# A change to a kernel

A Trainium2 kernel in raw Bass. Each change is traced through the code before it is run; then its result is given, and at the end why.

## The inputs

From the reference program:

~~~python
kernel_name = 'mk_vit_tower_d1_tok_img512_r4_1c4fde'
~~~

The reference program's inputs, by name, type and shape:

~~~text
x: float32 [8, 512, 64, 2]
L0_tok_w1: float32 [64, 8]
L0_tok_w2: float32 [64, 8]
L0_tok_w3: float32 [64, 64]
L0_tok_w4: float32 [64, 8]
L0_tok_w5: float32 [64, 8]
L0_tok_w6: float32 [64, 64]
L0_tok_w7: float32 [64, 8]
L0_tok_w8: float32 [64, 8]
L0_tok_w9: float32 [64, 64]
L0_tok_w10: float32 [64, 8]
L0_tok_w11: float32 [64, 8]
L0_tok_w12: float32 [64, 64]
L0_tok_alpha: float32 [1]
L0_tok_gamma: float32 [1]
L0_attn_norm_g: float32 [128]
L0_attn_norm_b: float32 [128]
L0_attn_W_in: float32 [256, 128]
L0_attn_W_res: float32 [256, 256]
L0_attn_A: float32 [256]
L0_attn_W_B: float32 [256, 128]
L0_attn_w_delta: float32 [128]
L0_attn_b_delta: float32 []
L0_attn_ro_g: float32 [256]
L0_attn_ro_b: float32 [256]
L0_attn_W_ro: float32 [128, 256]
L0_attn_b_ro: float32 [128]
L0_attn_W_gate: float32 [128, 128]
L0_attn_b_gate: float32 [128]
L0_ffn_Wa: float32 [3, 160, 160]
L0_ffn_ba: float32 [3, 160]
L0_ffn_Ws: float32 [3, 160, 160]
L0_ffn_bs: float32 [3, 160]
~~~

## The kernel

This version passes the check below. Parts that the changes do not touch are left out, as marked.

~~~python
from contextlib import ExitStack
import numpy as np
import concourse.bass as bass
from concourse import mybir
F32 = mybir.dt.float32
F16 = mybir.dt.float16
BF16 = mybir.dt.bfloat16
I32 = mybir.dt.int32
ALU = mybir.AluOpType
ACT = mybir.ActivationFunctionType
AX_X = mybir.AxisListType.X
B, L, C = 8, 512, 64
D = C // 8
P = 128
NA = 4
NQ = L // P
NT = NQ * B
H = 256
NH = H // P
# ... lines 20 to 22 left out
AHEAD = 9
# ... lines 24 to 33 left out
REGIONS = 4
# ... lines 35 to 41 left out
def build(nc, x, w_wall, w_mats, w_rows, out):
    ctx = ExitStack()
    with ctx:
# ... lines 45 to 78 left out
        early = ys[:, :, :].rearrange("p n t -> p (n t)")
        x_t = early[:, 0:B * L].rearrange("p (b l) -> p b l", b=B)
        wall_sq = early[:, B * L:B * L + 512]
        rounded = early[:, B * L + 512:B * L + 1024].bitcast(F16).rearrange("p (i l) -> p i l", i=2)
        res_abs = early[:, B * L + 1024:B * L + 1536]
# ... lines 84 to 121 left out
        h_all = sb("h_all", [P, NT, P])
        gate_all = sb("gate_all", [P, NT, P])
        xn = sb("xn", [P, B, 1 + L])
        xd = sb("xd", [P, 2 * P * B])
        z_all = sb("z_all", [P, NT])
# ... lines 127 to 136 left out
        delta = sb("delta", [P, NT])
        sp_tmp = sb("sp_tmp", [P, 3, NT])
# ... lines 139 to 152 left out
        PS = ctx.enter_context(nc.psum_tensor("PS", [P, 8, 512], F32))
        PRE = [PS[:, i, :].rearrange("p (r m t b) -> p r m t b", r=REGIONS, m=NH, b=B) for i in range(2)]
        X = [PS[:, 2 + a, :] for a in range(NA)]
        TURNED16 = X[0].bitcast(F16)[:, 0:P]
        OUT = PS[:, 6, 0:NA * PV].rearrange("p (a w) -> p a w", a=NA)
        SPARE = PS[:, 6, NA * PV:512]
        MISC = PS[:, 7, :]
        SPREAD = MISC[:, 288:292]
        KEPT = MISC[:, 512 - P:512]
# ... lines 162 to 201 left out
        prob_ready = sem("prob_ready")
# ... lines 203 to 222 left out
        xd_ready = sem("xd_ready")
# ... lines 224 to 228 left out
        sigma_ready = sem("sigma_ready")
# ... lines 230 to 246 left out
        gate_scaled = sem("gate_scaled")
        r_diff_ready = sem("r_diff_ready")
        r_blend = sem("r_blend")
        r_base_ready = sem("r_base_ready")
        h2_ready = sem("h2_ready")
        ln_stat_a = sem("ln_stat_a")
        ln_stats = sem("ln_stats")
        ln_var_ready = sem("ln_var_ready")
        ln_pow_ready = sem("ln_pow_ready")
        ln_dev_ready = sem("ln_dev_ready")
        r_out = sem("r_out")
        out_done = sem("out_done")
        halves_moved = sem("halves_moved")
        sigma_third = sem("sigma_third")
        sigma_last = sem("sigma_last")
        sp_first = sem("sp_first")
        ssm_halved = sem("ssm_halved")
        sp_first_ready = sem("sp_first_ready")
        FREE, TWO_FREE, FOUR_FREE, EIGHT_FREE, ROWS_FREE = 1, 2, 4, 8, NH * B
        start_free = (r_dev_ready, ln_stats)
        start_two_free = (ln_dev_ready, readout_scaled, r_gelu, h2_ready)
        def tile_q(j):
            return j // B
        def tiles_at(work, p, newest):
            for lag in range(3):
                j = newest - lag
                if 0 <= j < NT:
                    work(p + STEPS * lag, j)
# ... lines 275 to 280 stand in the diff
        FIRST_READ = FIRST_DECAY + 1
        LAGS = 5
        IN_SCAN = (BODIES - FIRST_READ) * 4
        FULL = NT - B
        SPLIT = NT - B + B // 2
        HALF = P // 2
        THIRD = HALF // 2
        FED_EARLY = STEPS - 4
        assert IN_SCAN == SPLIT
        def h_of(j):
            return h_all[:, j, :] if j < FULL else h_last[:, j - FULL, :]
        def gate_of(j):
            return gate_all[:, j, :] if j < FULL else gate_last[:, j - FULL, :]
        sums_last = [one[:, FULL:NT, :] for one in (h_all, gate_all)]
        def last_quarter(j):
            pair, late = (j - FULL) % (B // 2), (j - FULL) // (B // 2)
            return pair * 2 * P + late * P
        def fed_for(j):
            return (j // 4 if j < FULL else 2 * (NQ - 1) + (j - FULL) // 2 if j < SPLIT else 2 * NQ - 1) * 8 + 8
        def body_readouts(readout, t, i):
            n = (i - FIRST_READ) * 4 + t // 4
            active = range(LAGS) if not isinstance(i, int) else range(min(LAGS, n + 1))
            readout(t % 4, n, (t // 4) % 2, active)
        def rest_of_readouts(readout):
            for n in range(IN_SCAN, NT + LAGS - 1):
                for u in range(4):
                    readout(u, n, n % 2, range(max(0, n - NT + 1), LAGS), alone=True)
        def read_banks(n, e):
# ... lines 309 to 315 left out
        def _(sp):
# ... lines 317 to 320 left out
            sp.wait_ge(h_ready, NT)
            for half in range(2):
                for side in range(2):
                    rows_to, rows_from = (slice(n * HALF, n * HALF + HALF) for n in (side, half))
                    sp.dma_start(h_last[rows_to, half * B // 2:half * B // 2 + B // 2, :],
                                 h_all[rows_from, FULL + side:NT:2, :]).then_inc(halves_moved, 16)
            sp.wait_ge(gate_scaled, NT)
            for half in range(2):
                for side in range(2):
                    rows_to, rows_from = (slice(n * HALF, n * HALF + HALF) for n in (side, half))
                    sp.dma_start(gate_last[rows_to, half * B // 2:half * B // 2 + B // 2, :],
                                 gate_all[rows_from, FULL + side:NT:2, :]).then_inc(halves_moved, 16)
# ... lines 333 to 335 left out
            for j in range(FULL, NT):
# ... lines 337 to 342 left out
            sp.wait_ge(out_done, 16 * (NT + B))
        @block.gpsimd
        def _(pool):
# ... lines 346 to 352 left out
            pool.sem_inc(sigma_ready, ROWS_FREE)
# ... lines 354 to 364 left out
            pool.wait_ge(rows_cleared, 1)
            g.memset(shift_rows[:, :].rearrange("p (a r) -> p a r", a=NA)[:, :, STACK - 1:STACK], SHIFT_UP)
            g.memset(minus_one[:, :], -1.0)
            g.memset(xn[:, :, 0:1], 0.0)
            g.memset(keep_row[:, :], KEEP)
            g.memset(r_eps[:, 0:1], H * EPS / LEAK ** 2)
            g.memset(r_eps[:, 1:2], H * EPS)
            g.memset(ro_pair[:, :, P:P + 1], -1.0 / H)
            g.memset(values[:, :, :, C:PV], 1.0).then_inc(const_ready, 1)
            def root(first, last, n):
                pool.wait_ge(sc_step, n)
                g.tensor_tensor(s_two[:, first:last], s_col[:, first:last], minus_half[:, :].to_broadcast([P, last - first]), ALU.pow
                                ).then_inc(sc_root, 1)
            def low_part(j, a):
                pool.wait_ge(prob_ready, j * NA + a + 1)
                if j > 0:
                    pool.wait_ge(pv_done, (j - 1) * NA + a + 1)
                g.tensor_tensor(prob_lo[:, a, :], prob[:, a, :], prob_hi[:, a, :], ALU.subtract).then_inc(prob_lo_ready, 1)
            def norm_root(j):
                pool.wait_ge(stat_ready, j + 1)
                small_j = small[:, j % 2, :]
                g.tensor_tensor(small_j[:, 2:4], small_j[:, 0:2], minus_half[:, :].to_broadcast([P, 2]), ALU.pow).then_inc(norm_ready, 1)
            def gate_scale(j):
                pool.wait_ge(norm_ready, j + 1)
                if j > 1:
                    pool.wait_ge(gate_raw, j - 1)
                small_j = small[:, j % 2, :]
                g.tensor_scalar(small_j[:, 4:5], small_j[:, 0:1], small_j[:, 2:3], small_j[:, 3:4], ALU.mult, ALU.mult
# ... lines 393 to 402 stand in the diff
                pool.wait_ge(mix_made, 1)
                pool.wait_ge(scaled, 2)
                for b in range(B):
                    last = g.tensor_scalar(mix_s[:, b, :], mix[:, :], inv_s[:, b:b + 1], None, ALU.mult)
                last.then_inc(mix_ready, 1)
            root(0, 1, 1)
            pool.wait_ge(rows_loaded, 16)
            g.memset(mix[:, 1:2], 1.0)
            g.memset(mix[:, 3:4], 1.0)
            g.tensor_copy(mix[:, 0:1], alpha_col)
            g.tensor_copy(mix[:, 2:3], gamma_col).then_inc(mix_made, 1)
            root(1, B, 2)
            mixes()
            for j in range(AHEAD - 1):
                for a in range(NA):
                    low_part(j, a)
                norm_root(j)
                gate_scale(j)
            for i in range(FIRST_DECAY):
                for p in range(STEPS):
                    tiles_at(work, p, i + AHEAD)
            def readout(u, n, e, active, alone=False):
                def blend_ends(j):
                    now = h_of(j)
                    if j == FULL:
                        pool.wait_ge(halves_moved, 16 * 8)
                    pool.wait_ge(r_diff_ready, j + 1)
                    g.tensor_tensor(r_diff, r_diff, gate_of(j), ALU.mult
# ... lines 431 to 467 left out
            pool.wait_ge(h_ready, NT)
            pool.wait_ge(gate_scaled, NT)
# ... lines 470 to 477 left out
        def _(act):
# ... lines 479 to 503 left out
                act.reg_load(e_of[b], e_col[0:1, b:b + 1].bitcast(I32))
            def weights_of(j, a):
                if a == 0:
                    act.wait_ge(turned_ready, j + 1)
                if j > 0:
                    act.wait_ge(prob_lo_ready, (j - 1) * NA + a + 1)
                a_.activation(prob[:, a, :], X[a], ACT.Exp, scale=e_of[j % B])
            def high_part(j, a):
                if j > 0:
                    act.wait_ge(pv_done, (j - 1) * NA + a + 1)
                a_.activation(prob_hi[:, a, :], X[a], ACT.Exp, scale=e_of[j % B]).then_inc(prob_ready, 1)
            def heads(j):
                act.wait_ge(coef_ready, j + 1)
                for k in range(2):
                    last = a_.activation(o_mul[:, k, :], OUT[:, 2 * k, 0:C], ACT.Copy, scale=coef[:, 2 * k:2 * k + 1])
                last.then_inc(o_ready, 1)
            def gate_tanh(j):
                act.wait_ge(gate_raw, j + 1)
                a_.activation(gate_all[:, j, :], gate_pre[:, :], ACT.Tanh, scale=0.5).then_inc(gate_ready, 1)
            def gate_half(j):
                act.wait_ge(gate_ready, j + 1)
                a_.activation(gate_all[:, j, :], gate_all[:, j, :], ACT.Identity, scale=0.5, bias=half_col[:, :]).then_inc(gate_scaled, 1)
            def work(p, j):
                a = of_a(p, 8, 2)
                if a is not None:
                    weights_of(j, a)
                a = of_a(p, 9, 2)
                if a is not None:
# ... lines 532 to 540 stand in the diff
                pre = PRE[t % 2][:, r, :, t // 2, :]
                a_.activation(y16[:, :].rearrange("p (m b) -> p m b", m=NH), pre, ACT.Tanh, scale=back).then_inc(y16_ready, 1)
                a_.activation(ys[:, :, bass.ds(i * STEPS + (1 + t), 1)].rearrange("p (m b) o -> p m (b o)", m=NH), pre,
                              ACT.Tanh, scale=back).then_inc(acted, 1)
                a_.activation(kp[:, :].rearrange("p (m b) -> p m b", m=NH), pre, ACT.Copy, scale=keep_scale
                              ).then_inc(kp_ready, 1)
            for b in range(5):
                square(b)
            evacuate(0, 0)
            evacuate(0, 1)
            for b in range(5, B):
                square(b)
            take_scale(0)
            evacuate(0, 2)
            evacuate(0, 3)
            for j in range(AHEAD - 1):
                weights_of(j, 0)
                weights_of(j, 1)
                high_part(j, 0)
                if j == 0:
                    evacuate(1, 0)
                high_part(j, 1)
                if j == 0:
                    evacuate(1, 1)
                weights_of(j, 2)
                if j + 1 < B:
                    evacuate(j + 1, 2)
                high_part(j, 2)
# ... lines 569 to 580 left out
            for p in range(8, STEPS):
                work(p, AHEAD - 1)
                if p == 13:
                    gate_tanh(AHEAD - 2)
# ... lines 585 to 589 left out
            for i in range(FIRST_DECAY):
                for t in range(STEPS):
                    scan(t, i, i % REGIONS)
                    if t == 5 and i < AHEAD - 1:
# ... lines 594 to 597 left out
                    tiles_at(work, t, i + AHEAD)
# ... lines 599 to 637 left out
            a_.activation(sp_tmp[:, 0, FULL:NT], sp_tmp[:, 0, FULL:NT], ACT.Exp, scale=-1.0).then_inc(sp_ready, 1)
            act.wait_ge(pv_done, NA * NT)
            for t in range(STEPS):
                scan(t, FIRST_DECAY, FIRST_DECAY % REGIONS)
# ... lines 642 to 644 left out
            for i in range(FIRST_READ, BODIES):
                for t in range(STEPS):
                    scan(t, i, i % REGIONS)
# ... lines 648 to 654 left out
        def _(dve):
# ... lines 656 to 671 left out
            def wall_norms():
# ... lines 673 to 679 left out
                seq(v.reduce_max(col_max[:, :], X[0], AX_X))
# ... lines 681 to 694 left out
                seq(v.tensor_scalar(up[:, at], s_two[:, at], SHIFT / SHIFT_UP, UP_MAX, ALU.mult, ALU.min))
                seq(v.tensor_scalar(up[:, at], up[:, at], pat[:, 3:4], None, ALU.mult))
                v.scalar_tensor_tensor(k_bias[:, at], up[:, at], -1.0, shift_pat[:, :].to_broadcast([P, size]), ALU.mult, ALU.add)
                v.scalar_tensor_tensor(e_col[:, at], inv_s[:, at], float(D) ** -0.5, inv_s[:, at], ALU.mult, ALU.mult
                                       ).then_inc(scaled, 1)
            def stack(b, k):
                n_ = b * 4 + k
                dve.wait_ge(rounded_ready, n_ + 1)
                if k < 2:
                    out_, exact = (q_stack, k_stack)[k][:, b, :], pick_s[:, k, b:b + 1]
                    v.scalar_tensor_tensor(out_, PS[:, n_ % 2, :], exact, rounded[:, k, :], ALU.mult, ALU.subtract).then_inc(stacked, 1)
                else:
                    vals = values[:, b * NQ + 2 * (k - 2):b * NQ + 2 * (k - 2) + 2, :, :].rearrange("p n a w -> p (n a) w")
                    v.scalar_tensor_tensor(vals[:, :, PV:VW], PS[:, n_ % 2, :].rearrange("p (a c) -> p a c", c=C), s_col[:, b:b + 1],
                                           vals[:, :, 0:C], ALU.mult, ALU.subtract).then_inc(stacked, 1)
            def in_magnitudes():
                seq(v.tensor_scalar(ro_tmp[:, :], in_raw, -1.0, None, ALU.mult))
                seq(v.tensor_tensor(ro_tmp[:, :], ro_tmp[:, :], in_raw, ALU.max))
            def row_bounds():
                v.tensor_tensor(gate_t[:, P:P + 1], cols[:, 0:1], cols[:, 2:3], ALU.mult)
                v.reduce_max(setup[:, 17:18], ro_tmp[:, :], AX_X)
                seq(v.tensor_scalar(setup[:, 20:22], cols[:, 0:2], -1.0, None, ALU.mult))
                seq(v.tensor_tensor(setup[:, 20:22], setup[:, 20:22], cols[:, 0:2], ALU.max))
                v.scalar_tensor_tensor(setup[:, 18:19], setup[:, 20:21], NORM_MAX, setup[:, 21:22], ALU.mult, ALU.add
                                       ).then_inc(bounds_ready, 1)
                v.tensor_tensor(setup[:, 11:12], cols[:, 1:2], cols[:, 2:3], ALU.mult).then_inc(cvec_ready, 1)
            def all_bounds():
                dve.wait_ge(bounds_turned, 1)
# ... lines 723 to 736 stand in the diff
                for m in range(NH):
                    last = v.tensor_scalar(ro_s[:, m, :], ro_raw[:, m, :], ro_g_cols[:, m:m + 1], float(H) ** 0.5, ALU.mult, ALU.mult)
                last.then_inc(ro_scaled, 1)
            def first_states():
                v.memset(y16[:, :], 0.0).then_inc(y16_ready, 1)
                v.memset(y_lo[:, :], 0.0).then_inc(lo_ready, 1)
                v.memset(kp[:, :], 0.0).then_inc(kp_ready, 1)
                v.memset(kp_lo[:, :], 0.0).then_inc(kp_lo_ready, 1)
            def place_keep():
                dve.wait_ge(const_ready, 3)
                v.tensor_copy(KEPT, keep_row[:, :]).then_inc(keep_placed, 1)
            def take_bounds():
                dve.wait_ge(bounds_spread, 1)
                dve.wait_ge(rows_loaded, 16)
                v.tensor_tensor(setup[:, 12:13], SPREAD[:, 3:4], b_delta_col, ALU.add)
                v.tensor_copy(setup[:, 19:22], SPREAD[:, 0:3]).then_inc(bounds_taken, 1)
            def reach_of_sum():
                dve.wait_ge(bounds_taken, 1)
                seq(v.tensor_tensor(setup[:, 22:23], setup[:, 20:21], setup[:, 21:22], ALU.mult))
                seq(v.scalar_tensor_tensor(setup[:, 22:23], setup[:, 22:23], P / H, setup[:, 19:20], ALU.mult, ALU.add))
                seq(v.tensor_scalar(setup[:, 22:23], setup[:, 22:23], 2.0 ** -100, None, ALU.max))
            def powers_of_two():
                seq(v.scalar_tensor_tensor(setup[:, 4:5], setup[:, 22:23], 2.0 ** -12, setup[:, 19:20], ALU.mult, ALU.max))
                for one in (setup[:, 4:5], setup[:, 22:23]):
                    seq(v.tensor_scalar(one.bitcast(I32), one.bitcast(I32), 0x7F800000, None, ALU.bitwise_and))
            def inverse_powers():
                v.reciprocal(setup[:, 5:6], setup[:, 4:5])
# ... lines 764 to 791 left out
            def top_of(j, a):
                dve.wait_ge(scored, j * NA + a + 1)
                v.reduce_max(top[:, a:a + 1], X[a], AX_X).then_inc(top_ready, 1)
# ... lines 795 to 816 left out
            def low_part(j, a):
                dve.wait_ge(prob_ready, j * NA + a + 1)
# ... lines 819 to 850 left out
                b, q = j % B, j // B
                v.tensor_scalar(xn[:, b, 1 + q * P:1 + q * P + P], MISC[:, 0:P], cols[:, 0:1], cols[:, 1:2], ALU.mult, ALU.add).then_inc(xn_ready, 1)
            def difference(j):
                b, q = j % B, j // B
                now, last = (xn[:, b, 1 + q * P - back:1 + q * P - back + P] for back in range(2))
                dst = xd[:, :].rearrange("p (q t b) -> p q t b", q=2, b=B)
                dve.wait_ge(xn_ready, j + 1)
                v.scalar_tensor_tensor(dst[:, q % 2, :, b], last, -KEEP, now, ALU.mult, ALU.add).then_inc(xd_ready, 1)
            def gate_in(j):
                dve.wait_ge(gated, j + 1)
                dve.wait_ge(gscale_ready, j + 1)
                if j > 0:
                    dve.wait_ge(gate_ready, j)
                v.tensor_copy(z_all[:, j:j + 1], MISC[:, P:P + 1])
                v.scalar_tensor_tensor(gate_pre[:, :], MISC[:, 0:P], small[:, j % 2, 4:5], b_gate_row, ALU.mult, ALU.add
                                       ).then_inc(gate_raw, 1)
            def work(p, j):
                a = of_a(p, 1, 1)
                if a is not None:
                    top_of(j, a)
                if p == 5:
                    shift(j)
                    shift_rest(j)
                if p == 21:
                    sums_inverse(j)
                    coefficients(j)
                if p == 6:
                    queries(j)
# ... lines 879 to 894 stand in the diff
                n = i * STEPS + (t + 1)
                dve.wait_ge(acted, n)
                v.tensor_tensor(y_lo[:, :], ys[:, :, bass.ds(i * STEPS + (1 + t), 1)].rearrange("p n o -> p (n o)"), y16[:, :],
                                ALU.subtract).then_inc(lo_ready, 1)
                dve.wait_ge(kp_ready, n + 1)
                if i < FIRST_DECAY:
                    v.tensor_tensor(kp_lo[:, :].rearrange("p (m b) -> p m b", m=NH), kp[:, :].rearrange("p (m b) -> p m b", m=NH), kp_hi,
                                    ALU.subtract).then_inc(kp_lo_ready, 1)
                else:
                    v.scalar_tensor_tensor(kp_lo[:, :].rearrange("p (m b) -> p m b", m=NH), PRE[t % 2][:, r, :, t // 2, :], setup[:, 24:25],
                                           kp_hi, ALU.mult, ALU.subtract
                                           ).then_inc(kp_lo_ready, 1)
            def softplus_step(k, cols, step, exp_ready):
                z, small_exp, ratio, square, series = z_all[:, cols], sp_tmp[:, 0, cols], sp_tmp[:, 0, cols], sp_tmp[:, 1, cols], sp_tmp[:, 2, cols]
                if k == 4:
                    dve.wait_ge(exp_ready, 1)
                elif k > 0:
                    dve.wait_ge(step, 1 if k == 2 else 2 if k == 3 else k)
                if k == 0:
                    one = v.tensor_scalar(z, z, setup[:, 12:13], None, ALU.add)
                elif k == 1:
                    one = v.tensor_scalar(square, z, -1.0, None, ALU.mult)
                elif k == 2:
                    one = v.tensor_scalar(delta[:, cols], z, 0.0, None, ALU.max)
                elif k == 3:
                    one = v.tensor_tensor(small_exp, z, square, ALU.max)
                elif k == 4:
                    one = v.tensor_scalar(square, small_exp, 2.0, None, ALU.add)
                elif k == 5:
                    one = v.reciprocal(square, square)
                elif k == 6:
                    one = v.tensor_tensor(ratio, small_exp, square, ALU.mult)
                elif k == 7:
                    one = v.tensor_tensor(square, ratio, ratio, ALU.mult)
                elif k == 8:
                    one = v.tensor_scalar(series, square, 1.0 / 15, None, ALU.mult)
                elif k < 15:
                    one = v.scalar_tensor_tensor(series, series, 1.0 / (2 * (15 - k) + 1), square, ALU.add, ALU.mult)
                elif k == 15:
                    one = v.scalar_tensor_tensor(series, series, 1.0, ratio, ALU.add, ALU.mult)
                else:
                    one = v.scalar_tensor_tensor(delta[:, cols], series, 2.0, delta[:, cols], ALU.mult, ALU.add)
                one.then_inc(step, 1)
            def softplus_first(t, i):
                def steps(first, last):
                    for k in range(first, last):
                        softplus_step(k, slice(0, FULL), sp_first, sp_first_ready)
                if (t, i) == (5, 16):
# ... lines 943 to 949 stand in the diff
                    for k in range(first, last):
                        softplus_step(k, slice(FULL, NT), sp_step, sp_ready)
                if (t, i) == (14, FIRST_DECAY - 1):
                    dve.wait_ge(gate_raw, NT)
                    steps(0, 4)
                if (t, i) == (15, FIRST_DECAY - 1):
                    steps(4, 7)
                if i == FIRST_DECAY and t < 3:
                    steps(7 + 3 * t, 10 + 3 * t)
                if (t, i) == (3, FIRST_DECAY):
                    steps(16, 17)
            def sigma_row(m, j, at, size, done, keep=keep_row):
                col = tile_q(j) * P + at
                row = ys[:, bass.ds(m * B + j % B, 1), bass.ds(col + 1, size)].rearrange("p o n -> p (o n)")
                v.tensor_tensor_scan(row, keep[:, 0:size], row, ys[:, bass.ds(m * B + j % B, 1), bass.ds(col, 1)]
                                     .rearrange("p o n -> p (o n)"), ALU.mult, ALU.add).then_inc(done, 1)
            def sigma(t, i):
                def rows_of(j, m, keep):
# ... lines 968 to 975 stand in the diff
                if FIRST_READ <= i < FIRST_READ + 5 and t in late:
                    n = 1 + 3 * (i - FIRST_READ) + late.index(t)
                    rows_of(STEPS + n // NH, n % NH, keep_row)
                if i == BODIES - 4 and t == 7:
                    dve.wait_ge(halves_moved, 16 * 8)
                if i in (BODIES - 4, BODIES - 3) and t in (7, 14):
                    half(2 * (i - BODIES + 4) + (t - 7) // 7)
                if i == BODIES - 2 and t % 4 > 1:
                    half(4 + t // 4 * 2 + t % 4 - 2)
                if i == BODIES - 1 and t in (2, 3, 6, 7):
                    half(12 + (2, 3, 6, 7).index(t))
                if i == BODIES - 1 and t in (0, 1, 4, 5):
                    third((0, 1, 4, 5).index(t))
                if i == BODIES - 1 and t >= 8:
                    third(4 + t - 8)
                    if t >= 12:
                        third(t)
            def last_sums(n, at, size, done):
                m, b = n % NH, n // NH
                dst = sums_last[m].rearrange("p (h k) (s n) -> p h k s n", h=2, s=2)[:, :, b // 2, b % 2, :]
                raw = ys[:, m * B + b, L - P:1 + L]
                first = raw[:, 0:1] if at == 0 else dst[:, (at - 1) // HALF, (at - 1) % HALF:(at - 1) % HALF + 1]
                v.tensor_tensor_scan(dst[:, at // HALF, at % HALF:at % HALF + size], keep_row[:, 0:size], raw[:, 1 + at:1 + at + size], first,
                                     ALU.mult, ALU.add).then_inc(done, 1)
            def half(n):
                dve.wait_ge(sigma_ready, (FULL - B + n // NH) * NH + NH + ROWS_FREE)
                last_sums(n, 0, HALF, sigma_half)
            def third(n):
# ... lines 1004 to 1028 left out
            for j in range(AHEAD - 1):
# ... lines 1030 to 1074 left out
            hat(AHEAD - 2)
            hat_copy(AHEAD - 2)
            normed(AHEAD - 2)
            difference(AHEAD - 2)
            readout_weights()
            gate_in(AHEAD - 2)
            for a in range(NA - 1):
                low_part(AHEAD - 1, a)
            for i in range(FIRST_DECAY):
                for t in range(STEPS):
                    scan(t, i, i % REGIONS)
                    sigma(t, i)
                    input_rows(t, i)
                    tiles_at(work, t, i + AHEAD)
# ... lines 1089 to 1101 left out
            def feed(s, c):
                if s > 0:
                    recur(s - 1, c)
                elif not (isinstance(c, int) and c == 0):
# ... lines 1106 to 1128 left out
            def blend(j, e):
# ... lines 1130 to 1135 left out
                dve.wait_ge(gate_scaled, NT)
# ... lines 1137 to 1164 left out
            dve.wait_ge(pv_done, NA * NT)
            v.memset(ssm[:, :, 0, :].rearrange("p m (b n) -> p m b n", b=B)[:, :, :, P - 1:P], 0.0).then_inc(ssm_zeroed, 1)
            dve.wait_ge(ssm_zeroed, 1)
            for t in range(STEPS):
                scan(t, FIRST_DECAY, FIRST_DECAY % REGIONS)
                sigma(t, FIRST_DECAY)
                softplus(t, FIRST_DECAY)
# ... lines 1172 to 1174 left out
            for i in range(FIRST_READ, BODIES):
                for t in range(STEPS):
                    scan(t, i, i % REGIONS)
# ... lines 1178 to 1186 left out
                    elif t % 2 == 1 and f < 8 * 2 * NQ:
# ... lines 1188 to 1191 left out
        def _(pe):
# ... lines 1193 to 1228 left out
            def score(j, a):
# ... lines 1230 to 1232 left out
                if j > 0:
                    pe.wait_ge(prob_ready, (j - 1) * NA + a + 1)
                t_.matmul(X[a], q_stack[rows(a), b, q * P:q * P + P], k_stack[rows(a), b, :], start=True, stop=True
# ... lines 1236 to 1239 left out
            def turn_scores(j):
                b = j % B
                pe.wait_ge(q_ready, j + 1)
                for k in range(NQ):
                    for a in range(NA):
                        last = t_.matmul(X[a][:, k * P:k * P + P], k_stack[rows(a), b, k * P:k * P + P], q_tile[rows(a), :],
                                         start=k == 0, stop=k == NQ - 1, skip_group_check=True)
                last.then_inc(turned_ready, 1)
            def weigh_high(j, a):
                b = j % B
                pe.wait_ge(prob_ready, j * NA + a + 1)
                if j > 0 and a == 0:
                    pe.wait_ge(h_ready, j)
                if j < B:
                    pe.wait_ge(stacked, b * 4 + 4)
                for k in range(NQ):
                    lhs, vals = prob_hi[:, a, k * P:k * P + P], values[:, b * NQ + k, a, :]
                    t_.matmul(OUT[:, a, :], lhs, vals[:, 0:PV], start=a == 0 and k == 0, stop=False, skip_group_check=True)
                    t_.matmul(OUT[:, a, 0:C], lhs, vals[:, PV:VW], start=False, stop=False, skip_group_check=True)
            def weigh_low(j, a):
                b = j % B
                pe.wait_ge(prob_lo_ready, j * NA + a + 1)
                for k in range(NQ):
                    last = t_.matmul(OUT[:, a, :], prob_lo[:, a, k * P:k * P + P], values[:, b * NQ + k, a, 0:PV], start=False,
                                     stop=a == NA - 1 and k == NQ - 1, skip_group_check=True)
                last.then_inc(pv_done, 1)
            def turn_hat(j):
# ... lines 1267 to 1273 stand in the diff
            def gate(j):
                pe.wait_ge(hat_copied, j + 1)
                pe.wait_ge(xn_ready, j + 1)
                t_.matmul(MISC[:, 0:P + 1], x_hat_t[:, :], gate_t, start=True, stop=True).then_inc(gated, 1)
            def work(p, j):
                if p == 1:
                    for a in range(NA):
                        score(j, a)
                if p == 6:
                    turn_shift(j)
# ... lines 1284 to 1297 stand in the diff
                dst = PRE[t % 2][:, r, :, t // 2, :]
                def spread_out(wts, st):
                    for k in range(NH):
                        for m in range(NH):
                            t_.matmul(dst[:, m, :], wts[:, k, m * P:m * P + P], st[:, k * B:k * B + B], start=False, stop=False,
                                      skip_group_check=True)
                pe.wait_ge(y16_ready, n)
                spread_out(res_hi, y16)
                spread_out(res_lo, y16)
                pe.wait_ge(kp_ready, n)
                t_.matmul(dst, carry_id_top[:, :], kp_hi, start=False, stop=False,
                          skip_group_check=True)
                pe.wait_ge(lo_ready, n)
                spread_out(res_hi, y_lo)
                pe.wait_ge(kp_lo_ready, n)
                t_.matmul(dst, carry_id[:, :], kp_lo[:, :].rearrange("p (m b) -> p m b", m=NH), start=False, stop=True,
                          skip_group_check=True).then_inc(pre_ready, 1)
            def fill(m, par, i, r, regions=2):
                src = xd[:, :].rearrange("p (i t two b) -> p i two t b", i=2 * B, two=2, b=B)
                first = i % (2 * B)
                t_.matmul(PRE[par][:, r:r + regions, m, :, :], in_t[:, m * P:m * P + P], src[:, first:first + regions, par, :, :],
                          start=r == 0 and m == 0, stop=True, skip_group_check=True)
            def fills(t, i, r):
                if r == REGIONS - 1 and t == 15 and i < BODIES - 1:
                    fill(0, 0, i + 1, 0, 1)
                    fill(1, 0, i + 1, 0, 1)
                elif r < 2 and t in (4, 5, 8, 9):
                    fill((t - 4) // 4, (t - 1) % 2, i + 1, r + 1, 1 + r)
            def scan_body(t, i, r):
                scan(t, i, r)
                if r == 0 and t == 0:
                    fill(0, 1, i, 0, 1)
                    fill(1, 1, i, 0, 1)
                fills(t, i, r)
            def turn_bounds():
                pe.wait_ge(bounds_ready, 1)
                t_.matmul(X[1][0:3, 0:P], setup[:, 16:19], ident[:, :], start=True, stop=True).then_inc(bounds_turned, 1)
            def spread_bounds():
                pe.wait_ge(amax_ready, 1)
                pe.wait_ge(cvec_ready, 1)
                t_.matmul(SPREAD[:, 0:3], ones[0:3, :], bound_diag[0:3, :], start=True, stop=True, skip_group_check=True)
                t_.matmul(SPREAD[:, 3:4], ones[:, :], setup[:, 11:12], start=False, stop=True, skip_group_check=True
                          ).then_inc(bounds_spread, 1)
            def pad(at, size):
                t_.matmul(at[:, 0:size], ident16[:, :], ballast[:, 0:size], start=False, stop=True, skip_group_check=True)
            def pads(t, i):
# ... lines 1344 to 1358 stand in the diff
                            pad(X[1], 500)
                elif t in (8, 9, 10):
                    if early:
# ... lines 1362 to 1370 stand in the diff
                    pad(X[0], 430)
            pe.wait_ge(const_ready, 2)
            pe.wait_ge(ballast_ready, 1)
            for n in range(7):
                keep_clock(X[2])
            pe.wait_ge(walls_squared, 1)
            t_.matmul(X[0], ones[:, :], wall_sq, start=True, stop=True).then_inc(walls_summed, 1)
            sum_energy(0, 1, 0)
            project(0, 0)
            project(0, 1)
            for n in range(4):
                keep_clock(X[2])
            turn_bounds()
            for n in range(4):
                keep_clock(X[2])
            score(0, 0)
            spread_bounds()
            for a in range(1, NA):
                score(0, a)
            project(0, 2)
            pe.wait_ge(keep_placed, 1)
            sum_energy(1, B, 1)
            project(0, 3)
            pe.wait_ge(const_ready, 3)
            turn_shift(0)
            for j in range(AHEAD - 1):
                turn_scores(j)
                if j == 0:
# ... lines 1399 to 1406 left out
                if j == AHEAD - 2:
# ... lines 1408 to 1432 left out
                weigh_high(j, 3)
                if j + 2 < B:
                    project(j + 2, 1)
                else:
                    clock_bank(1, 4)
                weigh_low(j, 3)
                turn_shift(j + 1)
                if j > 0:
                    pe.wait_ge(gate_raw, j)
                    for n in range(2):
                        keep_clock(MISC, 256)
            turn_scores(AHEAD - 1)
            for n in range(4):
                keep_clock(PS[:, 1, :])
            turn_hat(AHEAD - 2)
            for n in range(3):
                keep_clock(PS[:, 1, :])
            weigh_high(AHEAD - 1, 0)
            gate(AHEAD - 2)
            for n in range(4):
                keep_clock(PS[:, 1, :])
            weigh_high(AHEAD - 1, 1)
            for n in range(4):
                keep_clock(PS[:, 1, :])
            weigh_high(AHEAD - 1, 2)
            pe.wait_ge(wt_ready, 2)
            pe.wait_ge(xd_ready, B)
            fill(0, 0, 0, 0, 1)
            fill(1, 0, 0, 0, 1)
            for i in range(FIRST_DECAY):
                for t in range(STEPS):
                    if t == 15 and i % REGIONS == REGIONS - 1:
                        pe.wait_ge(xd_ready, min(i + AHEAD, NT))
                    scan_body(t, i, i % REGIONS)
                    pads(t, i)
                    tiles_at(work, t, i + AHEAD)
            def feed(s, c):
                m, k = s // 4, s % 4
                pe.wait_ge(ssm_done, c * 8 + (s - 1) + EIGHT_FREE)
                t_.matmul(PS[:, 6 + s % 2, 0:P], b_t[:, m * P:m * P + P],
                          xn[:, (c % 2) * 4 + k, 1 + half_q(c) * P:1 + half_q(c) * P + P],
                          start=True, stop=True).then_inc(ssm_fed, 1)
            def spread_delta(n):
                c = n // 4
                if c >= 4:
                    pe.wait_ge(decayed, 2 * (c - 4) + 2)
                dst = PS[:, 2 + c % 4, (n % 4) * P:(n % 4) * P + P]
                if n >= FULL:
                    dst = PS[:, 2 + c % 4, :].rearrange("p (k h s n) -> p k h s n", h=2, s=2, n=HALF)[:, n % 4 // 2, :, n % 2, :]
                t_.matmul(dst, delta[:, n:n + 1].to_broadcast([P, P]), ident[:, :],
                          start=True, stop=True).then_inc(spread, 1)
            def read_one(r, m, j, e):
                bank = PS[:, read_banks(j, e) + r, :]
                if j < FULL:
                    src = ys[:, m * B + j % B, 1 + (j // B) * P:1 + (j // B) * P + P] if r == 0 else ssm[:, m, j // B + 1, (j % B) * P:(j % B) * P + P]
                else:
                    at = last_quarter(j)
                    src = sums_last[m][:, j - FULL, :] if r == 0 else ssm[:, m, NQ, at:at + P]
                if m == 0:
                    t_.transpose(bank[:, 0:P], src, ident[:, :])
                one = t_.matmul(bank[:, NH * P:NH * P + P + 1], src, ro_pair[:, m, :], start=m == 0, stop=m == NH - 1, skip_group_check=True)
                if m == 1:
                    one = t_.transpose(bank[:, P:2 * P], src, ident[:, :])
                one.then_inc(read_piece, 1)
            def readout(u, n, e, active, alone=False):
                if 1 in active and u == 0:
                    read_one(1, 1, n - 1, 1 - e)
                if 0 in active and u == 1:
                    if n < FULL:
                        pe.wait_ge(sigma_ready, NH * n + NH + ROWS_FREE)
                    elif n < SPLIT:
# ... lines 1504 to 1506 left out
                    if alone and n == IN_SCAN:
                        pe.wait_ge(ssm_done, NT * NH + EIGHT_FREE)
                    elif alone and n == IN_SCAN + 1:
# ... lines 1510 to 1522 left out
            pe.wait_ge(pv_done, NA * NT)
# ... lines 1524 to 1526 left out
            for t in range(STEPS):
                scan_body(t, FIRST_DECAY, FIRST_DECAY % REGIONS)
# ... lines 1529 to 1534 left out
            for i in range(FIRST_READ, BODIES):
                for t in range(STEPS):
                    scan_body(t, i, i % REGIONS)
# ... lines 1538 to 1581 left out
~~~

## The check

Each version is built for the chip and then run in the instruction-level simulator with its race detector on. The run must end, and the outputs must be finite and agree with the reference within bounds. A version can fail by a data race, a semaphore race, a deadlock, NaN or inf, wrong values, a read of memory that it has not written, or a refusal by the build. The simulator fills memory that was never written with NaN and refuses most reads of bytes that still belong to an earlier tile.

## Change 1, to the kernel above

~~~diff
--- before.py
+++ after.py
@@ -275,6 +275,10 @@
         def of_a(p, first, step):
             a = (p - first) // step
             return a if 0 <= a < NA and p == first + a * step else None
+        def hat_slot(p, j):
+            return p if j < NT - 1 else p - 1
+        def over_border(j):
+            return j >= AHEAD and (j - AHEAD) % REGIONS == REGIONS - 1
         def half_q(c):
             return c // 2
         FIRST_DECAY = NT - AHEAD + 1
@@ -393,10 +397,10 @@
                                 ).then_inc(gscale_ready, 1)
             def work(p, j):
                 i = j + p // STEPS - AHEAD
-                if p == 24:
+                if p == hat_slot(25, j):
                     pool.wait_ge(lo_ready, i * STEPS + p % STEPS + 2)
                     norm_root(j)
-                if p == 27:
+                if p == hat_slot(28, j):
                     pool.wait_ge(lo_ready, i * STEPS + p % STEPS + 2)
                     gate_scale(j)
             def mixes():
@@ -532,9 +536,9 @@
                     high_part(j, a)
                 if p == 22:
                     heads(j)
-                if p == (30 if j == NT - 1 else 32) and j >= AHEAD - 1:
+                if p == (30 if j == NT - 1 else 33) and j >= AHEAD - 1:
                     gate_tanh(j)
-                if p == (31 if j == NT - 1 else 35) and j >= AHEAD - 1:
+                if p == (31 if j == NT - 1 else 36) and j >= AHEAD - 1:
                     gate_half(j)
             def scan(t, i, r):
                 act.wait_ge(pre_ready, i * STEPS + (t + 1))
@@ -723,14 +727,14 @@
                 seq(v.reduce_max(bound_max[0:3, :], X[1][0:3, 0:P], AX_X))
                 v.tensor_scalar(bound_diag[0:3, :], ident[0:3, 0:3], bound_max[0:3, :], None, ALU.mult).then_inc(amax_ready, 1)
             def input_rows(t, i):
-                if (t, i) == (8, 0):
+                if (t, i) == (9, 0):
                     v.tensor_scalar(inv_a[:, :], a_row, 1e-8, None, ALU.add).then_inc(inv_a_step, 1)
                 for n in range(4):
-                    if (t, i) == ((15, 0), (8, 1), (15, 1), (8, 2))[n]:
+                    if (t, i) == ((6, 1), (9, 1), (6, 2), (9, 2))[n]:
                         dve.wait_ge(inv_a_step, 1)
                         quarter = inv_a[:, n * C:n * C + C]
                         v.reciprocal(quarter, quarter).then_inc(inv_a_step, 1)
-                if (t, i) == (15, 2):
+                if (t, i) == (6, 3):
                     dve.wait_ge(inv_a_step, 5)
                     v.scalar_tensor_tensor(b_t[:, :], b_raw, -1.0, inv_a[:, :], ALU.mult, ALU.mult).then_inc(b_t_ready, 1)
             def readout_gains():
@@ -879,16 +883,16 @@
                 a = of_a(p, 10, 2)
                 if a is not None:
                     low_part(j, a)
-                if p == 22:
+                if p == hat_slot(23, j):
                     head_sums(j)
-                if p == 23:
+                if p == hat_slot(24, j):
                     moments(j)
-                if p == 25:
+                if p == (27 if j < NT - 1 else 25):
                     hat(j)
-                if p == 27:
+                if p == (29 if j < NT - 1 else 27):
                     hat_copy(j)
                     normed(j)
-                if p == 29:
+                if p == (31 if j < NT - 1 else 29):
                     difference(j)
                     gate_in(j)
             def scan(t, i, r):
@@ -943,7 +947,7 @@
                     dve.wait_ge(gate_raw, FULL)
                 if t == 5 and 16 <= i < 22:
                     steps(3 * (i - 16), 3 * (i - 16) + 1)
-                if t == 9 and 16 <= i < 22:
+                if t == 11 and 16 <= i < 22:
                     steps(3 * (i - 16) + 1, min(17, 3 * (i - 16) + 3))
             def softplus(t, i):
                 def steps(first, last):
@@ -968,8 +972,8 @@
                     if m == 0:
                         dve.wait_ge(sigma_ready, (j - B) * NH + NH + ROWS_FREE)
                     sigma_row(m, j, 0, P, sigma_ready, keep)
-                if B <= i < FIRST_DECAY and t in (8, 15):
-                    rows_of(i - B, (8, 15).index(t), KEPT)
+                if B <= i < FIRST_DECAY and t in (6, 9):
+                    rows_of(i - B, (6, 9).index(t), KEPT)
                 late = (2, 6, 10)
                 if i == FIRST_DECAY and t == 1:
                     rows_of(STEPS, 0, keep_row)
@@ -1267,7 +1271,7 @@
                 pe.wait_ge(hat_ready, j + 1)
                 pe.wait_ge(keep_placed, 1)
                 if j >= AHEAD + B - 1:
-                    pe.wait_ge(sigma_ready, (j - AHEAD - B + 1) * NH + 1 + ROWS_FREE)
+                    pe.wait_ge(sigma_ready, (j - AHEAD - B + 1) * NH + NH + ROWS_FREE)
                 if j > 0:
                     pe.wait_ge(gate_raw, j)
                 t_.transpose(MISC[:, 0:P], x_hat[:, :], ident[:, :]).then_inc(hat_turned, 1)
@@ -1284,14 +1288,14 @@
                 if p == 7:
                     turn_scores(j)
                 for a in range(NA):
-                    if p == (12, 14, 15, 18)[a]:
+                    if p == ((11, 13, 18, 18) if over_border(j) else (11, 13, 15, 18))[a]:
                         weigh_high(j, a)
                 for a in range(NA):
-                    if p == (16, 16, 19, 19)[a]:
+                    if p == ((17, 19, 19, 20) if over_border(j) else (16, 16, 19, 19))[a]:
                         weigh_low(j, a)
-                if p == 27:
+                if p == hat_slot(28, j):
                     turn_hat(j)
-                if p == 29:
+                if p == hat_slot(30, j):
                     gate(j)
             def scan(t, i, r):
                 n = i * STEPS + (t + 1)
@@ -1344,15 +1348,11 @@
                 j = i + AHEAD
                 tile, early, fill_at = j < NT, j <= NT, i % REGIONS < 2 and t in (4, 5, 8, 9)
                 if t in (0, 2, 3):
-                    if early and (t > 0 or i % REGIONS > 0):
+                    if early and (t == 3 or i % REGIONS > 0):
                         pad(SPARE, 240)
                         pad(SPARE, 220)
-                elif t == 1:
-                    if early:
-                        pe.wait_ge(prob_ready, j * NA)
-                        pad(X[0], 360)
                 elif t in (4, 5, 6, 7):
-                    if tile:
+                    if tile and (t > 4 or i % REGIONS > 0):
                         pe.wait_ge(top_ready, j * NA + 2)
                         pad(X[1], 440)
                         if t == 6 or t < 6 and not fill_at:
@@ -1362,9 +1362,12 @@
                         pe.wait_ge(h_ready, j)
                         for n in range(2 if fill_at else 4):
                             pad(SPARE, 245)
-                elif tile and (t < 15 or i % REGIONS < REGIONS - 1):
+                elif tile and t > 10 and (t < 15 or i % REGIONS < REGIONS - 1):
                     pe.wait_ge(prob_ready, j * NA + 1)
                     pad(X[0], 440)
+                if t == 1 and early and not tile:
+                    pe.wait_ge(prob_ready, j * NA)
+                    pad(X[0], 360)
                 if early and not tile and (4 <= t <= 7 or t >= 11):
                     pe.wait_ge(prob_ready, NT * NA)
                     pad(X[0], 430)
~~~

### Trace

1. The diff, hunk by hunk.
 - Helpers `hat_slot` and `over_border`: no buffers.
 - Pool `work`: `norm_root` moves to p=25 and `gate_scale` to p=28 (24 and 27 for the last tile). `small`, lo_ready, norm_ready, gscale_ready.
 - Act: `gate_tanh` at p=33 and `gate_half` at p=36, except the last tile. `gate_all`, gate_ready, gate_scaled.
 - `input_rows`: new (t, i) points. `inv_a`, `b_t`, inv_a_step, b_t_ready.
 - DVE `work`: head_sums 23, moments 24, hat 27, hat_copy/normed 29, difference/gate_in 31; last tile 22, 23, 25, 27, 29. `x_hat`, `xn`, `xd`, MISC, xd_ready, gate_raw.
 - `softplus_first`: t=9 becomes t=11. `sp_tmp`, sp_first.
 - `sigma`: t=(8,15) becomes (6,9). `ys`, KEPT (bank 7), sigma_ready.
 - `turn_hat`: waits for both sigma rows.
 - PE `work`: weigh_high/weigh_low/turn_hat/gate slots. OUT (bank 6), MISC (bank 7).
 - `pads`: fewer pads; the t=1 pad is kept only for j=NT. SPARE, X[0], X[1].

2. Sizes. NT=4*8=32, FIRST_DECAY=32-9+1=24, FIRST_READ=25, FULL=24, SPLIT=28. The assert `IN_SCAN == SPLIT` gives (BODIES-25)*4=28, so BODIES=32, and 512 scan positions over 32 bodies give STEPS=16. `tiles_at` places tile j at slot p in body i=j-9+p//16, step t=p%16. The loop has bodies 0 to 23, so tile 31 reaches only p=31; every moved slot for it keeps its old number through `hat_slot` or the conditional, so no piece of tile 31 is lost.

3. Pool. Does `pool.wait_ge(lo_ready, i * STEPS + p % STEPS + 2)` still fit? lo_ready gets 1 from `first_states` and 1 per scan, so after DVE scan(t, i) it is i*16+t+2. At p=25 the wait is for step 9, and stat_ready from moments at p=24 (step 8) precedes it. gate_scale at step 12 precedes gate_in at step 15. It closes.

4. Act. gate_tanh(j) at p=33 waits gate_raw j+1, produced at DVE p=31, two steps earlier. gate_half at p=36 waits gate_ready j+1. For tile 30, p=33 and 36 fall at steps 1 and 4 of body 23, inside the loop; tile 31 follows at steps 14 and 15, after DVE gate_in at step 13. No cycle there.

5. `input_rows`. Body 0 step 9 gives inv_a_step 1; four reciprocals at (6,1), (9,1), (6,2), (9,2) bring it to 5; (6,3) waits 5. One engine makes all the increments, in this order. Closed. `softplus_first` keeps k=0 at (5,16), k=1,2 at (11,16) and so on; gate_raw 24 comes from gate_in(23) at body 15 step 15, before (5,16). The ACT exp between k=3 and k=4 is left out; DVE merely waits later for it.

6. DVE and PE chain for one ordinary tile within its second body: hat at step 11 sets hat_ready; turn_hat at step 12; hat_copy and normed at step 13; gate at step 14; difference and gate_in at step 15. Each consumer is at least one step behind its producer, taken by itself. The question is whether anything outside this chain needs the result of step 15 within the same body.

7. The consumers of xd_ready. PE holds the unchanged lines `if t == 15 and i % REGIONS == REGIONS - 1:` and `pe.wait_ge(xd_ready, min(i + AHEAD, NT))`, placed before `scan_body(t, i, i % REGIONS)`. The first trip is i=3: the wait is xd_ready ≥ 12. Tiles 0 to 7 supply 8 before the loop (PE itself waits `xd_ready, B` there, and `difference(AHEAD - 2)` is the eighth). Tiles 8, 9 and 10 have p=31 in bodies 0, 1 and 2, giving 11. The twelfth comes from difference(11). Tile 11 at p=31 is in body 11-9+1=3, step 15. Before the change it was p=29, step 13.

8. Can DVE reach difference(11) while PE is stopped at step 15? The DVE loop runs `scan(t, i, i % REGIONS)`, `sigma`, `input_rows`, then `tiles_at(work, t, i + AHEAD)`. In scan(15, 3), n=3*16+16=64 and `dve.wait_ge(acted, n)` needs acted 64. The 64th acted is the `ys` activation of ACT scan(15, 3), which first does `act.wait_ge(pre_ready, i * STEPS + (t + 1))`, that is pre_ready 64. The 64th pre_ready is incremented by the last matmul of PE scan(15, 3), which stands behind the xd_ready wait in PE's own stream. PE waits for DVE, DVE for ACT, ACT for PE.

9. Could an offset break the cycle? acted and pre_ready rise by one per scan and are waited with the scan's own number, so a free unit would let the first ACT scan read PRE before PE wrote it. A free unit in xd_ready would likewise defeat `pe.wait_ge(xd_ready, B)` in front of the first fill. The printed increment of xd_ready is only the one in `difference`. Queue order on each engine keeps the later difference behind the blocked scan wait. With the old p=29, DVE needed only scan(13), already issued by PE, so this stop was met without a cycle. The cycle stands on every schedule.

10. Sigma and MISC. Rows for j'=i-8 run at steps 6 and 9 of bodies 8 to 23; turn_hat(j) with j=i+8 waits (i-8)*2+2+16, both rows, before writing bank 7 at step 12 (step 11 for tile 31). The next KEPT read follows gate_in in DVE order, and gate_in waits `gated`. The destination of `turn_shift` at step 6 is left out. Body 8 lies after body 3 anyway.

11. weigh_high at 11, 13, 15 follows ACT high_part at 9, 11, 13; on border tiles 12, 16, 20, 24, 28 the order is high 0, high 1, low 0, high 2, high 3, low 1, low 2, low 3. Only high(0) has `start`, so one clear of bank 6 precedes all adds, and pv_done still counts a=0..3 in order. Tile 8's first three high parts precede the loop and its slots 11, 13, 15 are never replayed.

12. Pads. The removed t=1 wait is covered by `score` waiting prob_ready (j-1)*4+a+1 for each bank. The `t > 10` guard keeps t=1 out of the last arm. SPARE pads at step 3 precede low(3), so DVE has no pv_done yet for that tile. Removing pads drops no needed wait.

13. Weighing: the remaining moves close or start later, while the xd_ready cycle in body 3, step 15 is certain from printed lines. The forecast is a stall of PE, ACT and DVE there, with Pool and SP waiting behind them.

Verdict before the run: it deadlocks (chance of passing: 3 in 100).

### Result

The version deadlocked.

~~~text
DeadlockException: Deadlock detected!
simulate(): machine quiescent with 20 timeline(s) still parked — deadlock:
  core 0 I-12337: parked on SemWait { wait: SyncWait { sync_type: semaphore, id: 168, ant_name: Some("xd_ready"), wait_mode: sem_ge_imm, wait_value: Some(12), wait_reg: None }, receive_overhead_ns: 12 }
  core 0 I-1833: parked on SemWait { wait: SyncWait { sync_type: semaphore, id: 167, ant_name: Some("pre_ready"), wait_mode: sem_ge_imm, wait_value: Some(64), wait_reg: None }, receive_overhead_ns: 8 }
  core 0 I-354: parked on SemWait { wait: SyncWait { sync_type: semaphore, id: 172, ant_name: Some("lo_ready"), wait_mode: sem_ge_imm, wait_value: Some(75), wait_reg: None }, receive_overhead_ns: 8 }
[cut]
~~~

## Trying a fix

Step 8 found this: `xd_ready` 12 is PE ahead of scan(15, 3), `pre_ready` 64 is ACT in that scan; `lo_ready` 75 is Pool waiting for body 4, step 9. The repair moves PE's wait between the scan and the fills that read `xd`, keeping every new slot.

~~~diff
--- before.py
+++ after.py
@@ -1324,4 +1324,5 @@
             def fills(t, i, r):
                 if r == REGIONS - 1 and t == 15 and i < BODIES - 1:
+                    pe.wait_ge(xd_ready, min(i + AHEAD, NT))
                     fill(0, 0, i + 1, 0, 1)
                     fill(1, 0, i + 1, 0, 1)
@@ -1465,6 +1466,4 @@
             for i in range(FIRST_DECAY):
                 for t in range(STEPS):
-                    if t == 15 and i % REGIONS == REGIONS - 1:
-                        pe.wait_ge(xd_ready, min(i + AHEAD, NT))
                     scan_body(t, i, i % REGIONS)
                     pads(t, i)
~~~

PE now issues scan(15, i) first, so ACT and DVE finish that scan and difference(i + 8) supplies the count. Bodies 3, 7, 11, 15 and 19 are all covered; body 23 has tile 31 at step 13. The scan reads no `xd`, and both fills still follow the wait. Body 27 repeats a wait for 32, already met. The remaining risk is a fault that the early stall hid, in left-out lines or later bodies. Chance of passing: 85 in 100.

The patched version passed the check.

The run confirms the cure: PE issues scan 15 before it waits, and `difference` needs no more of PE than that. Every moved slot stays, so nothing of the change is given up. The repeated wait in body 27 is redundant but harmless. By the same count, putting `difference` alone back at p=30 or 29 would also break this ring; neither was run. The patched version was not run on a chip.

## Why change 1 failed

A wait may stand in an engine's stream only where its producer can arrive without anything that stands behind that wait. This follows from queue order on PE, ACT and DVE. In the passing kernel p=29 protected the lines: step 13 needs only scans that PE had already issued.

A chip would hang too, since the cycle is in the code; the Trainium skill's page on debugging hangs lists unsatisfiable semaphore waits as a cause.

The trace in hindsight. The forecast was right; steps 7 and 8 decided it.

Step 12 is false in "DVE has no pv_done yet for that tile": on an ordinary tile `weigh_low` runs at 16, 16, 19, 19, so two increments are issued before step 3; on a border tile the one at 17 is. What is still missing is the full count of four.

Step 2 is false in "every moved slot for it keeps its old number": `over_border(31)` is false, so the first two `weigh_high` slots of tile 31 move from 12 and 14 to 11 and 13. Its conclusion holds, since no slot of that tile passes p=31.

Step 5's remark on the ACT exp and step 10's on `turn_shift` rested on left-out lines. Step 13's Pool waiting is confirmed; SP's wait is in no printed message. The failing run stopped in body 3 and so tested the doubts of steps 10 to 12 at most in part; the patched version keeps those moves and ran to the end.

To carry over. When a producer is moved later in a software-pipelined loop, recompute the step of its increment against every unchanged wait on that semaphore, and check whether the producer, or anything ahead of it in its engine's stream, needs something that stands behind that wait.
